# Recurrent time mixing, channel mixing and a top-4 mixture of experts layer

A Trainium2 kernel in raw Bass, and a series of changes to it. Each change is traced through the code, then its result is given.

The mix phase runs 16 tiles of 512 tokens through a pipeline in which step t works on tiles t, t - 1 and t - 2 and scatters the rows of tile t - 3. Each engine has its own instruction stream, and counted semaphores alone order them. Weights are split into float32r high and low parts, most of them in an SBUF arena of two halves of 65536 bytes, which the expert weights overwrite once the last tile has used them. DVE and PE rank each token's four experts, and Pool scatters the rows into per-expert lists in DRAM, with an overflow area for lists that are full. The expert phase then processes the lists in units of 128 rows, and the combine phase adds the gated results to the residual.

## The inputs

The reference program's inputs, by name, type and shape:

~~~text
L0_attn_x: float32 [8, 1024, 256]
L0_attn_ln1_g: float32 [256]
L0_attn_ln1_b: float32 [256]
L0_attn_ln2_g: float32 [256]
L0_attn_ln2_b: float32 [256]
L0_attn_Wr: float32 [256, 256]
L0_attn_Ww: float32 [256, 256]
L0_attn_Wk: float32 [256, 256]
L0_attn_Wv: float32 [256, 256]
L0_attn_Wo: float32 [256, 256]
L0_attn_time_decay: float32 [256]
L0_attn_time_first: float32 [256]
L0_attn_Wkey: float32 [1024, 256]
L0_attn_Wval: float32 [256, 1024]
L0_attn_Wrec: float32 [256, 256]
L0_ffn_expert_sel: float32 [32, 256]
L0_ffn_keys: float32 [32, 256, 128]
L0_ffn_values: float32 [32, 128, 256]
~~~

## The kernel

This version passes the check below. Parts that the changes do not touch are left out, as marked.

~~~python
from contextlib import ExitStack
import numpy as np
import concourse.bass as bass
from concourse import mybir
F32 = mybir.dt.float32
F32R = mybir.dt.float32r
BF16 = mybir.dt.bfloat16
U32 = mybir.dt.uint32
I32 = mybir.dt.int32
ALU = mybir.AluOpType
ACT = mybir.ActivationFunctionType
AX_X = mybir.AxisListType.X
P = 128
LN_EPS = 1e-5
WKV_EPS = 1e-8
B, S, D, F = 8, 1024, 256, 1024
E, DE, TOPK = 32, 128, 4
N = B * S
TILE = 512
NT = N // TILE
J = TILE // P
KD = D // P
KF = F // P
assert S == 2 * TILE and D == 256
ROW = D + TOPK
BLOCK = 256
SUB = BLOCK // P
MAIN = N - TILE
LIST = MAIN + BLOCK
OVERFLOW = E * LIST
EMPTY = OVERFLOW + TOPK * TILE
LIST_ROWS = EMPTY + BLOCK
assert (TOPK + 1) * (MAIN + 1) > N * TOPK
RING = 8
UNIT = P
UNITS = -(-((N * TOPK - E) // UNIT + E) // (SUB * RING)) * SUB * RING
NSTEPS = UNITS // SUB
NBLOCKS = UNITS
OUT_ROWS = N * TOPK
W = KD * DE + D
LOADS = 8
ROUND_FIRST, SPLIT_FIRST = 3, 4
FILLS = 4
RESID_PIECES = 4
RESID_PIECE = N // P // RESID_PIECES
PART = E // LOADS
SPACED = 2 * OUT_ROWS
C_IDENT, C_TRI, C_EXPERT, C_LIST, C_OUTROW, C_BLOCK = 0, 128, 256, 288, 320, 336
C_END = C_BLOCK + UNITS
def after(eng, sem, count):
    if isinstance(count, int) and count <= 0:
        return
    eng.wait_ge(sem, count)
def program(nc, x, w_time, w_out, w_rec, w_key, w_val, ln_params, decay_in, sel_in, expert_in,
            consts_in, out, lists, expert_rows, residual):
    with ExitStack() as whole:
        def sem(name):
            return whole.enter_context(nc.semaphore(name))
        def keep(name, shape, dt=F32):
            return whole.enter_context(nc.sbuf_tensor(name, shape, dt))
# ... lines 61 to 69 left out
        HALF = E * W * 4
# ... lines 71 to 89 left out
def mix_phase(nc, mix, sem, g):
# ... lines 91 to 98 left out
    def sb(name, shape, dt=F32):
        return mix.enter_context(nc.sbuf_tensor(name, shape, dt))
    taken = [0, 0]
    def shared(half, name, shape, dt=F32R):
        start = taken[half]
        taken[half] += int(np.prod(shape)) * 4
        assert taken[half] <= g["HALF"]
        return nc.alloc_sbuf_tensor_at(name, [P] + shape, dt, offset=g["arena_at"] + half * g["HALF"] + start)
    def parts(half, name, shape):
        hi = shared(half, f"{name}_hi", shape)
        start = taken[half]
        lo = shared(half, f"{name}_lo", shape)
        raw = nc.alloc_sbuf_tensor_at(f"{name}_raw", [P] + shape, F32,
                                      offset=g["arena_at"] + half * g["HALF"] + start)
        return hi, lo, raw
    LO_ROW, BIAS_ROWS = 32, P
    wt_hi, wt_lo, raw_t = parts(1, "wt", [4, KD, D])
    wo_hi, wo_lo, raw_o = parts(1, "wo", [KD, D])
    wk_hi, wk_lo, raw_k = parts(0, "wk", [KD, F])
    wv_hi, wv_lo, raw_v = parts(0, "wv", [KF, D])
    wr_hi, wr_lo = (sb(f"wr_{h}", [P, KD, D], F32R) for h in ("hi", "lo"))
    raw_r = nc.alloc_sbuf_tensor_at("wr_raw", [P, KD, D], F32, offset=g["arena_at"] + g["HALF"] - KD * D * 4)
    rec_bias = sb("rec_bias", [BIAS_ROWS, D], F32R)
# ... lines 122 to 139 left out
    KRING = 4
# ... lines 141 to 175 left out
    slot_f = sb("slot_f", [P, J * TOPK])
    slot = sb("slot", [P, 2, J * TOPK], U32)
    out_row = sb("out_row", [P, J, TOPK])
    expert = sb("expert", [P, J, TOPK])
    full_before = sb("full_before", [P, E])
    shift = sb("shift", [P, E])
    over = ksq[:, 3, 0:J * E].rearrange("p (j e) -> p j e", j=J)
    blocks_i = sb("blocks_i", [P, E], I32)
    blocks = sb("blocks", [P, E])
    upto = sb("upto", [P, E])
    diag = ksq[0:E, 2, 0:3 * E].rearrange("e (c f) -> e c f", c=3)
    column = sb("column", [E, 3])
    passed = sb("passed", [E, UNITS], BF16)
# ... lines 189 to 191 left out
    ps = mix.enter_context(nc.psum_tensor("ps", [P, 8, 512], F32))
    TR, PR, VAL, MISC = 0, 2, 4, 6
    PLAN = PR
    def per(n):
        return [sem(s) for s in n.split()]
    x_loaded = per("x_loaded_even x_loaded_odd")
# ... lines 198 to 215 left out
    rs_ready = per("rs1_ready rs2_ready rs3_ready")
    ln_step = per("ln1_step ln2_step ln3_step")
    over_done, area_cleared, eg_exp = per("over_done area_cleared eg_exp")
    plan_step, plan_counts, filled, experts_rounded, experts_split = per(
        "plan_step plan_counts filled experts_rounded experts_split")
    experts_loaded = [sem(f"experts_loaded_{n}") for n in range(LOADS)]
    den2_ready, yprod_ready, xx_ready, placed_ready, scattered_q = per(
        "den2_ready yprod_ready xx_ready placed_ready scattered_q")
    def settled_on(eng, s, count):
        if isinstance(count, int):
            eng.wait_ge(s, count)
        else:
            with eng.register() as value:
                eng.reg_mov(value, count)
                eng.wait_ge(setup_v, 1)
                eng.wait_ge(s, value)
    def landed(eng, sems, p, pair, back, each=1):
        after(eng, sems[(p - back) % 2], 16 * each * (pair + (p - back) // 2 + 1))
    STEPS = NT + 3
    OUTPUTS_AT, RANKS_AT, ROUTE_AT = 4, 2, 5
# ... lines 236 to 239 left out
    def run(eng, step):
        for t in range(4):
            step(t, t % 2, t // 2)
        with eng.Fori(2, NT // 2 - 1) as pair:
            step(2 * pair, 0, pair)
            step(2 * pair + 1, 1, pair)
        for t in range(NT - 2, STEPS):
            step(t, t % 2, t // 2)
    def part(n):
        return slice(n * PART, (n + 1) * PART)
    def fill(eng, first, end):
        eng.wait_ge(plan_counts, 1)
        for e in range(first, end, FILLS):
            _, at = nc.values_load_multi_w_load_instructions(
                fill_row[0:1, e:e + FILLS], engines=(eng.engine,), min_val=0, max_val=OVERFLOW - UNIT)
            for row in at:
                eng.dma_start(lists[bass.ds(row, UNIT), :], zeros[:]).then_inc(filled, 16)
        eng.wait_ge(filled, 16 * E)
    with nc.Block() as block:
        @block.sync
        def _(sp):
            sp.dma_start(x_sb[:, 0], x[0:TILE, :].rearrange("(j p) d -> p j d", p=P)).then_inc(x_loaded[0], 16)
            for name, to, source in (("decay", decay[:], "decay_in"), ("ln", ln[:], "ln_params"),
                                     ("t", raw_t[:], "w_time"), ("consts", consts[:], "consts_in"),
                                     ("o", raw_o[:], "w_out"), ("k", raw_k[:], "w_key"),
                                     ("r", raw_r[:], "w_rec"), ("v", raw_v[:], "w_val"),
                                     ("sel", sel[:], "sel_in")):
                sp.dma_start(to, g[source]).then_inc(loaded[name], 16)
            sp.wait_ge(setup_v, 1)
            for row in range(OVERFLOW, LIST_ROWS, UNIT):
                sp.dma_start(lists[row:row + UNIT, :], zeros[:]).then_inc(area_cleared, 16)
            def step(t, p, pair):
                has_t, has_u, has_v, has_next, _ = stages(t)
                if has_next:
                    after(sp, xx_ready, t)
                    sp.dma_start(x_sb[:, 1 - p], x[bass.ds((t + 1) * TILE, TILE), :]
                                 .rearrange("(j p) d -> p j d", p=P)).then_inc(x_loaded[1 - p], 16)
                if has_v:
                    after(sp, x1_ready, t - 1)
                    sp.dma_start(residual[bass.ds((t - 2) * TILE, TILE), :]
                                 .rearrange("(j p) d -> p j d", p=P), xp[:, p]).then_inc(x1_stored[p], 16)
                if isinstance(t, int) and t == NT:
                    sp.wait_ge(o_ready, NT)
                    sp.wait_ge(xp_ready, NT)
                    sp.wait_ge(t2_ready, 2 * NT)
                    for n in range(LOADS):
                        sp.dma_start(experts_raw[:, part(n), :], g["expert_in"][:, part(n), :]
                                     ).then_inc(experts_loaded[n], 16)
            run(sp, step)
            fill(sp, 0, E // 2)
            for stored in x1_stored:
                sp.wait_ge(stored, 16 * NT // 2)
        @block.tensor
        def _(pe):
# ... lines 294 to 297 left out
            def passes(bank, w_parts, x_parts, n_k, ready):
# ... lines 299 to 305 left out
                mm.then_inc(ready, 1)
            def t1(tile, q):
                after(pe, xn1_ready, tile + 1)
                after(pe, xn2t_ready, 2 * tile - 2)
                after(pe, rank_used, tile - 3)
                after(pe, eg_exp, tile - 2)
                for k in range(KD):
                    transposes(TR, xn1[:, q], k, t1_ready)
            def step(t, p, pair):
                has_t, has_u, has_v, has_next, _ = stages(t)
                U, V = t - 1, t - 2
# ... lines 317 to 321 left out
                        for k in range(KD):
                            transposes(TR, xn2, k, t2_ready)
                if isinstance(t, int) and t == 0:
                    pe.wait_ge(loaded["ln"], 16)
                    pe.wait_ge(loaded["t"], 16)
                    for m in range(8):
                        for k in range(KD):
                            mm = pe.matmul(ps[:, MISC, m:m + 1], raw_t[:, m // 2, k, (m % 2) * P:(m % 2 + 1) * P],
                                           ln[:, 1, k:k + 1], start=k == 0, stop=k == KD - 1)
                    mm.then_inc(bias_done, 1)
                    pe.wait_ge(loaded["consts"], 16)
                    t1(t, 0)
                    pe.wait_ge(split_lo, 1)
                if has_t:
                    for m in range(8):
                        if m == 0:
                            after(pe, xn1t_ready, 2 * t + 2)
                            after(pe, kr_ready, KF * (t - 1) - 1)
# ... lines 340 to 354 left out
                if isinstance(t, int) and t == 0:
                    pe.wait_ge(loaded["k"], 16)
                    for m in range(KF):
                        for k in range(KD):
                            pe.matmul(ps[:, MISC + 1, D + m:D + m + 1], raw_k[:, k, m * P:(m + 1) * P],
                                      ln[:, 3, k:k + 1], start=k == 0, stop=k == KD - 1)
                    pe.wait_ge(loaded["r"], 16)
                    for k in range(KD):
                        mm = pe.matmul(ps[0:BIAS_ROWS, MISC + 1, 0:D], bias_columns[:, k, :], raw_r[:, k, :],
# ... lines 364 to 490 left out
        def _(act):
# ... lines 492 to 495 left out
            def ln_apply(n, dst, src, tile, ready):
                act.wait_ge(rs_ready[n], tile + 1)
                for j in range(J):
                    ins = act.activation(dst[:, j, 0:D], src[:, j, :], ACT.Identity, scale=rs[:, n, j:j + 1],
                                         bias=shift_n[:, n, j:j + 1])
                ins.then_inc(ready, 1)
            def step(t, p, pair):
                has_t, has_u, has_v, has_next, _ = stages(t)
                U, V = t - 1, t - 2
                last = isinstance(t, int) and V == NT - 1
                if isinstance(t, int) and t == 0:
                    act.wait_ge(loaded["decay"], 16)
                    act.activation(decay[:], decay[:], ACT.Exp)
                    act.wait_ge(loaded["ln"], 16)
                    act.wait_ge(loaded["t"], 16)
                    for k in range(KD):
                        ins = act.activation(wt_hi[:, :, k, :], raw_t[:, :, k, :], ACT.Identity,
                                             scale=ln[:, 0, k:k + 1])
                    ins.then_inc(split_hi, 1)
                    act.wait_ge(x_loaded[0], 16)
                    ln_apply(0, xn1[:, 0], x_sb[:, 0], t, xn1_ready)
                    hi1(t)
                    act.wait_ge(loaded["o"], 16)
                    act.activation(wo_hi[:], raw_o[:], ACT.Copy).then_inc(split_hi, 1)
                    act.wait_ge(setup_v, 4)
                if has_t:
# ... lines 522 to 539 left out
                def relu(m):
                    if has_u:
                        act.wait_ge(key_ready, KF * U + m + 1)
                        if m >= KRING:
                            act.wait_ge(khi_ready, KF * U + m + 1 - KRING)
                        act.activation(kr[:, m % KRING, :], ps[:, PR + m % 2, :], ACT.Relu,
                                       bias=bias_k[:, m:m + 1]).then_inc(kr_ready, 1)
                def square(m):
                    if has_u:
                        act.wait_ge(kr_ready, KF * U + m + 1)
                        after(act, klo_ready, KF * U + m + 1 - KRING)
                        act.activation(ksq[:, m % KRING, :], kr[:, m % KRING, :], ACT.Square).then_inc(ksq_ready, 1)
                        act.activation(k_hi[:, m, :], kr[:, m % KRING, :], ACT.Square).then_inc(khi_ready, 1)
# ... lines 553 to 557 left out
                                       scale=-1.0).then_inc(eg_exp, 1)
                        act.wait_ge(eg_exp, V + 1)
                        act.activation(eg[:], eg[:], ACT.Identity, bias=ones_f[:, 0:1]).then_inc(eg_ready, 1)
                relu(0)
                relu(1)
                if last:
                    round_experts(0, ROUND_FIRST)
                if has_v:
                    landed(act, scattered, p, pair, 4, J * TOPK)
                    ln_apply(2, rows[:, p], xp[:, p], V, x3_ready)
                square(0)
                relu(2)
                if has_t:
                    for m in range(KD):
                        act.wait_ge(den_ready, 2 * t + m + 1)
                        act.activation(u[:, m, :], den[:, m, :], ACT.Identity, scale=2.0,
                                       bias=two_eps[:]).then_inc(den2_ready, 1)
                square(1)
                relu(3)
                if has_v:
                    for k in range(KD):
                        act.wait_ge(t3_ready, 2 * V + k + 1)
                        act.activation(x3t[:, k, :], ps[:, MISC + k, :], ACT.Copy).then_inc(x3t_ready, 1)
                if last:
                    round_experts(ROUND_FIRST, SPLIT_FIRST)
                relu(4)
                square(2)
                relu(5)
                square(3)
                exponentials()
                relu(6)
# ... lines 589 to 593 left out
                if has_u:
# ... lines 595 to 597 left out
                    for h in range(2):
                        ins = act.activation(th_c[:, 2 * h:2 * h + 2, :],
                                             ps[:, MISC + h, :].rearrange("p (j d) -> p j d", j=2),
                                             ACT.Tanh, scale=0.5)
                    ins.then_inc(thc_ready, 1)
                if has_next:
                    hi1(t + 1)
                def y_high():
                    if has_t:
                        for m in range(KD):
                            act.wait_ge(yprod_ready, 2 * t + m + 1)
                            act.activation(y_hi[:, m, :], th_r[:, m, :], ACT.Copy).then_inc(yhi_ready, 1)
                opening = isinstance(t, int) and t == NT - 1
# ... lines 611 to 617 left out
                if isinstance(t, int) and t == 0:
                    for n, (hi, raw) in enumerate(((wk_hi, raw_k), (wr_hi, raw_r), (wv_hi, raw_v))):
                        act.wait_ge(folded, n + 1)
                        act.activation(hi[:], raw[:], ACT.Copy).then_inc(split_hi, 1)
                if last:
                    round_experts(SPLIT_FIRST, LOADS)
            def round_experts(first, end):
                act.wait_ge(val_ready, NT)
                for n in range(first, end):
                    act.wait_ge(experts_loaded[n], 16)
                    act.activation(experts_w[:, 0, part(n), :], experts_raw[:, part(n), :],
                                   ACT.Copy).then_inc(experts_rounded, 1)
# ... lines 630 to 632 left out
        def _(dve):
            def settled(s, n):
                settled_on(dve, s, n)
            def ln_stats(n, src, tile):
                after(dve, rs_ready[n], tile)
                for j in range(J):
                    ins = dve.bn_stats(stats[:, n, j, :], src[:, j, :])
                ins.then_inc(stats_ready[n], 1)
            def ln_aggr(n, tile):
                settled(stats_ready[n], tile + 1)
                for j in range(J):
                    ins = dve.bn_aggr(mv[:, n, j, :], stats[:, n, j, :])
                ins.then_inc(mv_ready[n], 1)
            def lo1(tile):
                for k in range(KD):
                    dve.wait_ge(hi1_ready, 2 * tile + k + 1)
                    dve.tensor_tensor(xn1t_lo[:, k, :], ps[:, TR + k, :], xn1t_hi[:, k, :].bitcast(F32),
                                      ALU.subtract).then_inc(xn1t_ready, 1)
            def split(hi, lo, raw, n):
                dve.wait_ge(split_hi, n + 1)
                dve.tensor_tensor(lo[:], raw[:], hi[:].bitcast(F32),
                                  ALU.subtract).then_inc(split_lo, 1)
            def split_experts(first, end):
                for n in range(first, end):
                    dve.wait_ge(experts_rounded, n + 1)
                    dve.tensor_tensor(experts_w[:, 1, part(n), :], experts_raw[:, part(n), :],
                                      experts_w[:, 0, part(n), :].bitcast(F32),
                                      ALU.subtract).then_inc(experts_split, 1)
            def first_norm_stats(tile, q):
                ln_stats(0, x_sb[:, q], tile)
                ln_aggr(0, tile)
            def step(t, p, pair):
                has_t, has_u, has_v, has_next, _ = stages(t)
                U, V = t - 1, t - 2
                opening, closing = (isinstance(t, int) and t == n for n in (NT - 1, NT))
                if isinstance(t, int) and t == 0:
                    dve.memset(minus_half[:], -0.5)
                    dve.memset(two_eps[:], 2.0 * WKV_EPS)
                    dve.memset(ones_f[:], 1.0)
                    dve.memset(zeros[:], 0.0).then_inc(setup_v, 1)
                    dve.wait_ge(x_loaded[0], 16)
                    first_norm_stats(t, 0)
                    dve.wait_ge(setup_v, 1)
                    dve.tensor_copy(ones_bf[:], ones_f[:])
                    dve.tensor_copy(ones_rows[:], ones_f[0:BIAS_ROWS, :])
                    dve.tensor_copy(bias_columns[:], zeros[:, 0:KD * BIAS_ROWS].rearrange("p (k h) -> p k h", k=KD)
                                    ).then_inc(setup_v, 1)
                    dve.wait_ge(bias_done, 1)
                    dve.wait_ge(loaded["ln"], 16)
                    dve.tensor_copy(bias_t[:], ps[:, MISC, 0:8]).then_inc(setup_v, 1)
                    dve.wait_ge(setup_v, 2)
                    for row in (0, LO_ROW):
                        dve.tensor_copy(bias_columns[:, :, row], ln[:, 3, :])
                    dve.wait_ge(setup_v, 3)
                    dve.tensor_scalar(bias_t[:, 2:4], bias_t[:, 2:4], 0.5, None, ALU.mult).then_inc(setup_v, 1)
                    dve.wait_ge(loaded["consts"], 16)
                    dve.tensor_copy(tri_bf[:], consts[:, C_TRI:C_TRI + P])
                    dve.tensor_copy(list_end[:], consts[:, C_LIST:C_LIST + E])
                    dve.tensor_copy(out_row[:], consts[:, C_OUTROW:C_OUTROW + J * TOPK]
                                    .rearrange("p (j k) -> p j k", j=J))
                    dve.wait_ge(split_hi, 1)
                    for k in range(KD):
                        ins = dve.scalar_tensor_tensor(wt_lo[:, :, k, :], raw_t[:, :, k, :], ln[:, 0, k:k + 1],
                                                       wt_hi[:, :, k, :].bitcast(F32), ALU.mult, ALU.subtract)
                    ins.then_inc(split_lo, 1)
                    lo1(t)
                    split(wo_hi, wo_lo, raw_o, 1)
                if has_u:
                    dve.wait_ge(o_ready, U + 1)
                    landed(dve, x1_stored, p, pair, 3)
                    after(dve, x3_ready, U - 1)
                    for j in range(J):
                        ins = dve.scalar_tensor_tensor(
                            xp[:, 1 - p, j, :], xn1[:, 1 - p, j, :], ratio[:, 1 - p, j:j + 1],
                            ps[:, MISC + j // 2, (j % 2) * D:(j % 2 + 1) * D], ALU.mult, ALU.add)
                    ins.then_inc(xp_ready, 1)
                    dve.wait_ge(xp_ready, U + 1)
                    ln_stats(1, xp[:, 1 - p], U)
# ... lines 711 to 714 left out
                if has_v:
                    dve.wait_ge(thc_ready, V + 1)
                    dve.wait_ge(val_ready, V + 1)
                    for h in range(2):
                        part = th_c[:, 2 * h:2 * h + 2, :].rearrange("p j d -> p (j d)")
                        ins = dve.scalar_tensor_tensor(part, part, 1.0, ps[:, VAL + h, :], ALU.add, ALU.mult)
                    ins.then_inc(cm_ready, 1)
                    dve.wait_ge(xx_ready, V + 1)
                    dve.wait_ge(cm_ready, V + 1)
                    dve.tensor_tensor(xp[:, p], xp[:, p], th_c[:], ALU.add).then_inc(x1_ready, 1)
# ... lines 725 to 727 left out
                if has_t:
                    for m in range(KD):
                        dve.wait_ge(u_ready, 2 * t + m + 1)
                        dve.wait_ge(proj_ready, 8 * t + m + 5)
                        dve.tensor_tensor(u[:, m, :], ps[:, PR + m, :], u[:, m, :],
                                          ALU.subtract).then_inc(ku_ready, 1)
                if has_u:
                    for k in range(KD):
                        dve.wait_ge(hi2_ready, 2 * U + k + 1)
                        dve.tensor_tensor(xn2t_lo[:, k, :], ps[:, TR + k, :], xn2t_hi[:, k, :].bitcast(F32),
                                          ALU.subtract).then_inc(xn2t_ready, 1)
                if has_t:
                    for m in range(KD):
# ... lines 741 to 744 left out
                if isinstance(t, int) and V == NT - 1:
                    dve.wait_ge(rs_ready[2], NT)
                    split_experts(0, SPLIT_FIRST)
                def k_rest(m):
                    if has_u:
                        dve.wait_ge(ksq_ready, KF * U + m + 1)
                        dve.wait_ge(khi_ready, KF * U + m + 1)
                        dve.tensor_tensor(k_lo[:, m, :], ksq[:, m % KRING, :], k_hi[:, m, :].bitcast(F32),
                                          ALU.subtract).then_inc(klo_ready, 1)
                def scan(which, buf, m, before, ready):
                    if not has_t:
# ... lines 756 to 814 left out
                if isinstance(t, int) and t == 0:
# ... lines 816 to 821 left out
                    for raw in (raw_k, raw_r):
                        for k in range(KD):
                            ins = dve.tensor_scalar(raw[:, k, :], raw[:, k, :], ln[:, 2, k:k + 1], None, ALU.mult)
                        ins.then_inc(folded, 1)
                    dve.wait_ge(loaded["v"], 16)
                    dve.tensor_scalar(raw_v[:], raw_v[:], 0.5, None, ALU.mult).then_inc(folded, 1)
                if has_v and not opening:
                    route_slots(t, p, pair, V)
            RS = 6
            def route(t, p, pair, V):
# ... lines 832 to 836 left out
                for j in range(J):
                    ins = dve.max(top8[:, j, :], gate[:, j, :])
                ins.then_inc(route_step, 1)
                settled(route_step, RS * V + 2)
                for j in range(J):
                    ins = dve.max_index(top8_at[:, j, :], top8[:, j, :], gate[:, j, :])
                ins.then_inc(route_step, 1)
                dve.tensor_copy(gates[:, bass.ds(V * J, J), :], top8[:, :, 0:TOPK])
                after_route(3)
# ... lines 846 to 862 left out
            def route_slots(t, p, pair, V):
                dve.wait_ge(rank_ready, V + 1)
                dve.tensor_tensor(place[:], ps[:, TR, 0:J * E].rearrange("p (j e) -> p j e", j=J),
                                  list_end[:].unsqueeze(1).broadcast_to([P, J, E]),
                                  ALU.add).then_inc(place_ready, 1)
                dve.wait_ge(place_ready, V + 1)
                dve.tensor_tensor(list_end[:], ps[:, TR, J * E:(J + 1) * E], list_end[:],
                                  ALU.add).then_inc(rank_used, 1)
                if isinstance(t, int) and V == NT - 1:
                    overflow()
                dve.wait_ge(placed_ready, V + 1)
                dve.tensor_reduce(slot_f[:], chosen[:], AX_X, ALU.add).then_inc(place_summed, 1)
                dve.wait_ge(place_summed, V + 1)
                landed(dve, scattered, p, pair, 4, J * TOPK)
                dve.tensor_copy(slot[:, p, :], slot_f[:]).then_inc(slot_ready, 1)
            def overflow():
                n = [0]
                def chained(ins):
                    n[0] += 1
                    ins.then_inc(over_step, 1)
                    dve.wait_ge(over_step, n[0])
                first = consts[:, C_LIST:C_LIST + E]
                dve.wait_ge(rank_used, NT)
                chained(dve.tensor_tensor(count[:], list_end[:], first, ALU.subtract))
                chained(dve.tensor_scalar(upto[:], count[:], float(MAIN), None, ALU.min))
                dve.tensor_tensor(fill_row[:], upto[:], first, ALU.add).then_inc(plan_counts, 1)
                chained(dve.tensor_scalar(full[:], count[:], float(MAIN), None, ALU.is_gt))
                chained(dve.tensor_tensor_scan(full_before[:], zeros[:, 0:E], full[:], 0.0, ALU.add, ALU.add))
                chained(dve.tensor_tensor(full_before[:], full_before[:], full[:], ALU.subtract))
                chained(dve.tensor_scalar(shift[:], full_before[:], float(TILE), float(OVERFLOW - MAIN),
                                          ALU.mult, ALU.add))
                chained(dve.tensor_tensor(shift[:], shift[:], first, ALU.subtract))
                dve.wait_ge(place_ready, NT)
                chained(dve.tensor_tensor(over[:], place[:], first.unsqueeze(1).broadcast_to([P, J, E]),
                                          ALU.subtract))
                chained(dve.tensor_scalar(over[:], over[:], float(MAIN), None, ALU.is_ge))
                chained(dve.tensor_tensor(over[:], over[:], shift[:].unsqueeze(1).broadcast_to([P, J, E]),
                                          ALU.mult))
                dve.tensor_tensor(place[:], place[:], over[:], ALU.add).then_inc(over_done, 1)
            def make_plan():
                n = [0]
                def chained(ins):
                    n[0] += 1
                    ins.then_inc(plan_step, 1)
                    dve.wait_ge(plan_step, n[0])
                dve.wait_ge(plan_counts, 1)
                chained(dve.tensor_scalar(blocks_i[:], count[:], float(UNIT - 1), None, ALU.add))
                chained(dve.tensor_scalar(blocks_i[:], blocks_i[:], UNIT.bit_length() - 1, None,
                                          ALU.logical_shift_right))
                chained(dve.tensor_copy(blocks[:], blocks_i[:]))
                chained(dve.tensor_tensor_scan(upto[:], zeros[:, 0:E], blocks[:], 0.0, ALU.add, ALU.add))
                for c, row in enumerate((upto, blocks, full)):
                    chained(dve.tensor_tensor(diag[:, c, :], row[0:E, :], ident[0:E, 0:E], ALU.mult))
                chained(dve.tensor_reduce(column[:], diag[:], AX_X, ALU.add))
                dve.tensor_scalar(passed[:], consts[0:E, C_BLOCK:C_END], column[:, 0:1], None, ALU.is_ge)
                dve.tensor_scalar(spread[:, 0, :], ones_bf[0:E, :], column[:, 1:2], None, ALU.mult)
                dve.tensor_scalar(spread[:, 1, :], ones_bf[0:E, :], column[:, 2:3], None,
                                  ALU.mult).then_inc(plan_counts, 1)
                dve.wait_ge(plan_counts, 3)
                dve.tensor_copy(pe_[:], ps[:, PLAN, 0:UNITS])
                dve.tensor_tensor(pb[:], consts[:, C_BLOCK:C_END], ps[:, PLAN + 1, 0:UNITS], ALU.subtract)
                chained(dve.tensor_copy(pf[:], ps[:, PLAN + 2, 0:UNITS]))
                chained(dve.tensor_scalar(plan_mark[:], pe_[:], 1.0, float(SPACED), ALU.add, ALU.mult))
                chained(dve.tensor_scalar(plan_expert[:], pe_[:], float(E - 1), None, ALU.min))
                chained(dve.tensor_scalar(pt[:], pe_[:], float(LIST), None, ALU.mult))
                chained(dve.scalar_tensor_tensor(pr[:], pb[:], float(UNIT), pt[:], ALU.mult, ALU.add))
                chained(dve.scalar_tensor_tensor(pt[:], pf[:], float(TILE), pt[:], ALU.mult, ALU.subtract))
                chained(dve.tensor_scalar(pt[:], pt[:], float(OVERFLOW - MAIN), None, ALU.add))
                chained(dve.scalar_tensor_tensor(pt[:], pb[:], float(MAIN // UNIT), pt[:], ALU.is_ge, ALU.mult))
                chained(dve.tensor_tensor(pr[:], pr[:], pt[:], ALU.add))
                chained(dve.tensor_scalar(pt[:], pr[:], -1.0, float(EMPTY), ALU.mult, ALU.add))
                chained(dve.scalar_tensor_tensor(pt[:], pe_[:], float(E), pt[:], ALU.is_ge, ALU.mult))
                dve.tensor_tensor(plan_row[:], pr[:], pt[:], ALU.add).then_inc(plan_ready, 1)
            over_step = sem("over_step")
            place_summed = sem("place_summed")
            run(dve, step)
            make_plan()
            split_experts(SPLIT_FIRST, LOADS)
        @block.gpsimd
        def _(pool):
            def ln_scale(n, tile):
                settled_on(pool, mv_ready[n], tile + 1)
                pool.tensor_scalar(ln_a[:, n, :], mv[:, n, :, 1], LN_EPS, 1.0, ALU.add,
                                   ALU.mult).then_inc(ln_step[n], 1)
                pool.tensor_scalar(minus_mean[:, n, :], mv[:, n, :, 0], 0.0, -1.0, ALU.add, ALU.mult)
                pool.wait_ge(ln_step[n], LN * tile + 1)
                pool.tensor_tensor(rs[:, n, :], ln_a[:, n, :], minus_half[:], ALU.pow).then_inc(ln_step[n], 1)
                pool.wait_ge(ln_step[n], LN * tile + 2)
                pool.tensor_tensor(shift_n[:, n, :], minus_mean[:, n, :], rs[:, n, :],
                                   ALU.mult).then_inc(rs_ready[n], 1)
            LN = 2
            L0 = 7
            def ln0_scale(tile, q):
# ... lines 956 to 974 left out
                pool.tensor_tensor(shift_n[:, 0, :], minus_mean[:, 0, :], rs[:, 0, :],
                                   ALU.mult).then_inc(rs_ready[0], 1)
            def split(n, hi, lo, raw):
                pool.wait_ge(split_hi, n + 3)
                pool.tensor_tensor(lo[:], raw[:], hi[:].bitcast(F32), ALU.subtract).then_inc(split_rest, 1)
            def scatter(t, q, first, last):
                if not stages(t)[4]:
                    return
                if first == 0:
                    if isinstance(t, int) and t == NT + 2:
                        pool.wait_ge(area_cleared, 16 * (LIST_ROWS - OVERFLOW) // UNIT)
                    settled_on(pool, slot_ready, t - 2)
                for n in range(first, last):
                    pool.indirect_dma_start(
                        lists, bass.IndirectOffsetOnAxis(ap=slot[:, q, n:n + 1], axis=0),
                        rows[:, q, n // TOPK, :], None).then_inc(scattered[q], 16)
            def step(t, p, pair):
                has_t, has_u, has_v, has_next, _ = stages(t)
                U, V = t - 1, t - 2
                if isinstance(t, int) and t == 0:
                    ln0_scale(t, 0)
                opening, closing, ending = (isinstance(t, int) and t == n for n in (NT - 1, NT, NT + 1))
                def places(tile):
                    pool.wait_ge(place_ready, tile + 1)
                    if isinstance(tile, int) and tile == NT - 1:
                        pool.wait_ge(over_done, 1)
                    pool.tensor_tensor(chosen[:].rearrange("p (j k) e -> p j k e", j=J),
                                       chosen[:].rearrange("p (j k) e -> p j k e", j=J),
                                       place[:].unsqueeze(2).broadcast_to([P, J, TOPK, E]),
                                       ALU.mult).then_inc(placed_ready, 1)
                if has_u:
                    ln_scale(1, U)
                    if isinstance(t, int) and U == 0:
                        split(1, wr_hi, wr_lo, raw_r)
                        split(2, wv_hi, wv_lo, raw_v)
                if closing:
                    places(V - 1)
                ahead = 6 if ending else 2
                scatter(t, 1 - p, 0, ahead)
                if has_u:
                    pool.wait_ge(xn2_ready, U + 1)
                    pool.tensor_tensor(xp[:, 1 - p], xp[:, 1 - p], x_sb[:, 1 - p], ALU.add).then_inc(xx_ready, 1)
                if has_v:
                    if not isinstance(V, int) or V > 0:
                        settled_on(pool, x3_ready, V)
                    ln_scale(2, V)
                scatter(t, 1 - p, ahead, 6)
                if has_next:
                    ln0_scale(t + 1, 1 - p)
                scatter(t, 1 - p, 6, 10)
                if has_t:
                    for m in range(KD):
                        pool.wait_ge(thn_ready, 2 * t + m + 1)
                        pool.wait_ge(rden_ready, 2 * t + m + 1)
                        pool.tensor_tensor(th_r[:, m, :], th_r[:, m, :], u[:, m, :],
                                           ALU.mult).then_inc(yprod_ready, 1)
                scatter(t, 1 - p, 10, 16)
                if isinstance(t, int) and t == 0:
                    split(0, wk_hi, wk_lo, raw_k)
                if has_v and not opening:
                    places(V)
            run(pool, step)
            for done in scattered:
                pool.wait_ge(done, 16 * NT // 2 * J * TOPK)
def expert_phase(nc, scope, sem, g):
    ident, plan_ready = g["ident"], g["plan_ready"]
    plan_expert, plan_row, plan_mark = g["plan_expert"], g["plan_row"], g["plan_mark"]
    lists, expert_rows = g["lists"], g["expert_rows"]
    resid, residual, resid_loaded = g["resid"], g["residual"], g["resid_loaded"]
    def sb(name, shape, dt=F32):
        return scope.enter_context(nc.sbuf_tensor(name, shape, dt))
    def sems(name, n):
        return [sem(f"{name}_{i}") for i in range(n)]
    w = g["experts_w"]
    SLOTS = RING // 2
    H_LAG, Y_LAG = 2, 4
    HBANKS, YBANKS = 2, 2
# ... lines 1052 to 1058 left out
    ps = scope.enter_context(nc.psum_tensor("ps2", [P, 8, 512], F32))
    XT, H, Y = 0, SLOTS, SLOTS + HBANKS
# ... lines 1061 to 1073 left out
    def expert_of(eng, unit):
        return eng.value_load(plan_expert[0:1, bass.ds(unit, 1)], min_val=0, max_val=E - 1)
# ... lines 1076 to 1079 left out
    def enters(i):
        return not isinstance(i, int) or i < NSTEPS
    def lagging(i, lag):
        return not isinstance(i, int) or lag <= i < NSTEPS + lag
    def settled_on(eng, s, n, also=None):
        if isinstance(n, int):
            eng.wait_ge(s, n)
            if also:
                eng.wait_ge(also, n)
        else:
            with eng.register() as value:
                eng.reg_mov(value, n)
                eng.wait_ge(plan_ready, 1)
                eng.wait_ge(s, value)
                if also:
                    eng.wait_ge(also, value)
    with nc.Block() as block:
        @block.sync
        def _(sp):
            def step(i, r, ring):
                at = of_units(sp, plan_row, i, LIST_ROWS - UNIT)
                after(sp, x_ready, i - SLOTS + 1)
                for s, row in enumerate(at):
                    sp.dma_start(xr[:, r % SLOTS, s, :], lists[bass.ds(row, UNIT), :]
                                 ).then_inc(rows_loaded[r % SLOTS], 16)
            loop(sp, step)
            sp.wait_ge(y_done, NSTEPS)
            for n in range(RESID_PIECES):
                groups = slice(n * RESID_PIECE, (n + 1) * RESID_PIECE)
                sp.dma_start(resid[:, groups, :], residual[n * RESID_PIECE * P:(n + 1) * RESID_PIECE * P, :]
                             .rearrange("(g p) d -> p g d", p=P)).then_inc(resid_loaded[n > 0], 16)
# ... lines 1111 to 1214 left out
        def _(pool):
            def step(i, r, ring):
                settled_on(pool, ycopy_ready, i + 1, dest_ready)
                for s in range(SUB):
                    pool.indirect_dma_start(
                        expert_rows, bass.IndirectOffsetOnAxis(ap=dest[:, r, s:s + 1], axis=0), y[:, r, s, :],
                        None, bounds_check=OUT_ROWS - 1, oob_is_err=False).then_inc(sent[r], 16)
            loop(pool, step)
            for r in range(RING):
                pool.wait_ge(sent[r], 16 * SUB * NSTEPS // RING)
def combine_phase(nc, scope, sem, g):
    gates, expert_rows, resid, out = g["gates"], g["expert_rows"], g["resid"], g["out"]
    resid_loaded = g["resid_loaded"]
    GROUPS = 2
    STEPS = N // P // GROUPS
    DEPTH = 8
    ye = scope.enter_context(nc.sbuf_tensor("ye", [P, DEPTH, GROUPS, TOPK, D], F32))
# ... lines 1232 to 1234 left out
    ADDS = TOPK * GROUPS
# ... lines 1236 to 1244 left out
        def _(sp):
            def step(i, r, ring):
                tokens = GROUPS * P
                after(sp, sum_step, ADDS * (i - DEPTH + 1))
                sp.dma_start(ye[:, r], expert_rows[bass.ds(i * (tokens * TOPK), tokens * TOPK), :]
                             .rearrange("(g p k) d -> p g k d", p=P, k=TOPK)).then_inc(ye_loaded[r], 16)
            loop(sp, step)
        @block.vector
        def _(dve):
            def step(i, r, ring):
                if r == 0:
                    first = isinstance(ring, int) and ring == 0
                    dve.wait_ge(resid_loaded[not first], 16 if first else 16 * (RESID_PIECES - 1))
                dve.wait_ge(ye_loaded[r], 16 * (ring + 1))
                for k in range(TOPK):
                    for j in range(GROUPS):
                        if k > 0:
                            dve.wait_ge(sum_step, ADDS * i + (k - 1) * GROUPS + j + 1)
                        acc = resid[:, bass.ds(i * GROUPS + j, 1), :].rearrange("p a d -> p (a d)")
                        dve.scalar_tensor_tensor(
                            acc, ye[:, r, j, k, :],
                            gates[:, bass.ds(i * GROUPS + j, 1), k:k + 1].rearrange("p a b -> p (a b)"),
                            acc, ALU.mult, ALU.add).then_inc(sum_step, 1)
            loop(dve, step)
        @block.scalar
        def _(act):
            def step(i, r, ring):
                act.wait_ge(sum_step, ADDS * (i + 1))
                act.dma_start(out[bass.ds(i * (GROUPS * P), GROUPS * P), :].rearrange("(g p) d -> p g d", p=P),
                              resid[:, bass.ds(i * GROUPS, GROUPS), :]).then_inc(stored, 16)
            loop(act, step)
            act.wait_ge(stored, 16 * STEPS)
def kernel(**inputs):
# ... lines 1278 to 1307 left out
    for name, v in laid.items():
        arrays[f"in_{name}"] = np.ascontiguousarray(v)
        args[name] = nc.dram_tensor(f"in_{name}", v.shape, mybir.dt.from_np(v.dtype), kind="ExternalInput").ap()
    args["out"] = nc.dram_tensor("out_dram", (N, D), F32, kind="ExternalOutput").ap()
    args["lists"] = nc.dram_tensor("lists", (LIST_ROWS, ROW), F32, kind="Internal").ap()
    args["expert_rows"] = nc.dram_tensor("expert_rows", (N * TOPK, D), F32, kind="Internal").ap()
    args["residual"] = nc.dram_tensor("residual", (N, D), F32, kind="Internal").ap()
# ... lines 1315 to 1318 left out
~~~

## The check

Each version is built for the chip and then run in the instruction-level simulator with its race detector on. The run must end, and the outputs must be finite and agree with the reference within bounds. A version can fail by a data race (a PSUM bank conflict among them), a semaphore race, a deadlock, NaN or inf, wrong values, a read of memory that it has not written, or a refusal by the build. The simulator fills memory that was never written with NaN and refuses most reads of bytes that still belong to an earlier tile.

## Change 1, to the kernel above

~~~diff
--- before.py
+++ after.py
@@ -112,7 +112,9 @@
                                       offset=g["arena_at"] + half * g["HALF"] + start)
         return hi, lo, raw
     LO_ROW, BIAS_ROWS = 32, P
-    wt_hi, wt_lo, raw_t = parts(1, "wt", [4, KD, D])
+    wt_hi, wt_lo = (shared(1, f"wt_{h}", [4, KD, D]) for h in ("hi", "lo"))
+    raw_t = nc.alloc_sbuf_tensor_at("wt_raw", [P, 4, KD, D], F32,
+                                    offset=g["arena_at"] + g["HALF"] - 5 * KD * D * 4)
     wo_hi, wo_lo, raw_o = parts(1, "wo", [KD, D])
     wk_hi, wk_lo, raw_k = parts(0, "wk", [KD, F])
     wv_hi, wv_lo, raw_v = parts(0, "wv", [KF, D])
@@ -325,12 +327,13 @@
                     pe.wait_ge(loaded["ln"], 16)
                     pe.wait_ge(loaded["t"], 16)
                     for m in range(8):
+                        if m == 5:
+                            pe.wait_ge(loaded["consts"], 16)
+                            t1(t, 0)
                         for k in range(KD):
                             mm = pe.matmul(ps[:, MISC, m:m + 1], raw_t[:, m // 2, k, (m % 2) * P:(m % 2 + 1) * P],
                                            ln[:, 1, k:k + 1], start=k == 0, stop=k == KD - 1)
                     mm.then_inc(bias_done, 1)
-                    pe.wait_ge(loaded["consts"], 16)
-                    t1(t, 0)
                     pe.wait_ge(split_lo, 1)
                 if has_t:
                     for m in range(8):
@@ -677,8 +680,15 @@
                     dve.tensor_copy(ones_rows[:], ones_f[0:BIAS_ROWS, :])
                     dve.tensor_copy(bias_columns[:], zeros[:, 0:KD * BIAS_ROWS].rearrange("p (k h) -> p k h", k=KD)
                                     ).then_inc(setup_v, 1)
+                    dve.wait_ge(loaded["ln"], 16)
+                    dve.wait_ge(loaded["t"], 16)
+                    dve.wait_ge(split_hi, 1)
+                    for k in range(KD):
+                        ins = dve.scalar_tensor_tensor(wt_lo[:, :, k, :], raw_t[:, :, k, :], ln[:, 0, k:k + 1],
+                                                       wt_hi[:, :, k, :].bitcast(F32), ALU.mult, ALU.subtract)
+                    ins.then_inc(split_lo, 1)
+                    lo1(t)
                     dve.wait_ge(bias_done, 1)
-                    dve.wait_ge(loaded["ln"], 16)
                     dve.tensor_copy(bias_t[:], ps[:, MISC, 0:8]).then_inc(setup_v, 1)
                     dve.wait_ge(setup_v, 2)
                     for row in (0, LO_ROW):
@@ -690,12 +700,6 @@
                     dve.tensor_copy(list_end[:], consts[:, C_LIST:C_LIST + E])
                     dve.tensor_copy(out_row[:], consts[:, C_OUTROW:C_OUTROW + J * TOPK]
                                     .rearrange("p (j k) -> p j k", j=J))
-                    dve.wait_ge(split_hi, 1)
-                    for k in range(KD):
-                        ins = dve.scalar_tensor_tensor(wt_lo[:, :, k, :], raw_t[:, :, k, :], ln[:, 0, k:k + 1],
-                                                       wt_hi[:, :, k, :].bitcast(F32), ALU.mult, ALU.subtract)
-                    ins.then_inc(split_lo, 1)
-                    lo1(t)
                     split(wo_hi, wo_lo, raw_o, 1)
                 if has_u:
                     dve.wait_ge(o_ready, U + 1)
~~~

The change moves `raw_t` from the bytes of `wt_lo` to its own place in the first half, issues `t1(t, 0)` inside the bias loop, and computes `wt_lo` before the wait on `bias_done`. Two things are to be checked: whether `raw_t` shares no bytes with any tensor in use while it is read, and whether the waits on `xn1_ready`, `hi1_ready` and `bias_done` can all be met in the new order.

`raw_t` holds 4 * KD * D = 2048 floats, 8192 bytes per partition. Its offset in the first half is 65536 - 10240 = 55296, so it ends at 63488, where `raw_r` begins. The `parts` calls for `wk` and `wv` fill that half from 0 to 32768, and `wt_lo` stays in the second half. Expert weights come no earlier than SP's loads at `t == NT`, behind `sp.wait_ge(o_ready, NT)`, and `round_experts` writes behind `act.wait_ge(val_ready, NT)`. PE may therefore read `raw_t` while DVE writes `wt_lo`.

DVE issues `first_norm_stats(t, 0)` before the moved lines, so Pool can raise `rs_ready[0]`. ACT raises `split_hi` and then `xn1_ready` with no wait on the moved lines. PE closes bias groups 0 to 4 with `stop`, and `t1` then waits for `xn1_ready` 1; its other three counts are negative. `loaded["consts"]` comes from a DMA that SP issues without waiting. `t1_ready` lets `hi1` supply the two `hi1_ready` counts of `lo1(t)`. PE finishes groups 5 to 7 without DVE and raises `bias_done`, so every wait is met.

Verdict: it passes the check.

Result: the version passed the check.

## Change 2, on top of change 1

This one passes the check and is taken as given; a later change starts from it.

~~~diff
--- before.py
+++ after.py
@@ -1011,10 +1011,7 @@
                     if isinstance(t, int) and U == 0:
                         split(1, wr_hi, wr_lo, raw_r)
                         split(2, wv_hi, wv_lo, raw_v)
-                if closing:
-                    places(V - 1)
-                ahead = 6 if ending else 2
-                scatter(t, 1 - p, 0, ahead)
+                scatter(t, 1 - p, 0, 2)
                 if has_u:
                     pool.wait_ge(xn2_ready, U + 1)
                     pool.tensor_tensor(xp[:, 1 - p], xp[:, 1 - p], x_sb[:, 1 - p], ALU.add).then_inc(xx_ready, 1)
@@ -1022,7 +1019,7 @@
                     if not isinstance(V, int) or V > 0:
                         settled_on(pool, x3_ready, V)
                     ln_scale(2, V)
-                scatter(t, 1 - p, ahead, 6)
+                scatter(t, 1 - p, 2, 6)
                 if has_next:
                     ln0_scale(t + 1, 1 - p)
                 scatter(t, 1 - p, 6, 10)
@@ -1035,8 +1032,14 @@
                 scatter(t, 1 - p, 10, 16)
                 if isinstance(t, int) and t == 0:
                     split(0, wk_hi, wk_lo, raw_k)
-                if has_v and not opening:
-                    places(V)
+                if has_v:
+                    pool.wait_ge(place_ready, V + 1)
+                    if isinstance(t, int) and V == NT - 1:
+                        pool.wait_ge(over_done, 1)
+                    pool.tensor_tensor(chosen[:].rearrange("p (j k) e -> p j k e", j=J),
+                                       chosen[:].rearrange("p (j k) e -> p j k e", j=J),
+                                       place[:].unsqueeze(2).broadcast_to([P, J, TOPK, E]),
+                                       ALU.mult).then_inc(placed_ready, 1)
             run(pool, step)
             for done in scattered:
                 pool.wait_ge(done, 16 * NT // 2 * J * TOPK)
~~~

## Change 3, to the kernel above

~~~diff
--- before.py
+++ after.py
@@ -30,7 +30,7 @@
 OVERFLOW = E * LIST
 EMPTY = OVERFLOW + TOPK * TILE
 LIST_ROWS = EMPTY + BLOCK
-assert (TOPK + 1) * (MAIN + 1) > N * TOPK
+assert (TOPK + 1) * (MAIN - TILE + 1) > MAIN * TOPK
 RING = 8
 UNIT = P
 UNITS = -(-((N * TOPK - E) // UNIT + E) // (SUB * RING)) * SUB * RING
@@ -40,6 +40,7 @@
 W = KD * DE + D
 LOADS = 8
 ROUND_FIRST, SPLIT_FIRST = 3, 4
+HELD = 8
 FILLS = 4
 RESID_PIECES = 4
 RESID_PIECE = N // P // RESID_PIECES
@@ -179,6 +180,7 @@
     expert = sb("expert", [P, J, TOPK])
     full_before = sb("full_before", [P, E])
     shift = sb("shift", [P, E])
+    full_from = sb("full_from", [P, E])
     over = ksq[:, 3, 0:J * E].rearrange("p (j e) -> p j e", j=J)
     blocks_i = sb("blocks_i", [P, E], I32)
     blocks = sb("blocks", [P, E])
@@ -875,30 +877,47 @@
                 dve.wait_ge(place_summed, V + 1)
                 landed(dve, scattered, p, pair, 4, J * TOPK)
                 dve.tensor_copy(slot[:, p, :], slot_f[:]).then_inc(slot_ready, 1)
-            def overflow():
+                if isinstance(t, int) and V == NT - 2:
+                    overflow_homes()
+                if isinstance(t, int) and V == NT - 1:
+                    list_ends()
+            def over_chain():
                 n = [0]
                 def chained(ins):
                     n[0] += 1
                     ins.then_inc(over_step, 1)
                     dve.wait_ge(over_step, n[0])
+                return chained
+            chained_over = over_chain()
+            def overflow_homes():
+                first = consts[:, C_LIST:C_LIST + E]
+                dve.wait_ge(rank_used, NT - 1)
+                dve.tensor_scalar(full_from[:], first, float(MAIN), None, ALU.add)
+                chained_over(dve.tensor_tensor(count[:], list_end[:], first, ALU.subtract))
+                chained_over(dve.tensor_scalar(full[:], count[:], float(MAIN - TILE), None, ALU.is_gt))
+                chained_over(dve.tensor_tensor_scan(full_before[:], zeros[:, 0:E], full[:], 0.0, ALU.add, ALU.add))
+                chained_over(dve.tensor_tensor(full_before[:], full_before[:], full[:], ALU.subtract))
+                chained_over(dve.tensor_scalar(shift[:], full_before[:], float(TILE), float(OVERFLOW - MAIN),
+                                               ALU.mult, ALU.add))
+                chained_over(dve.tensor_tensor(shift[:], shift[:], first, ALU.subtract))
+            def overflow():
+                dve.wait_ge(place_ready, NT)
+                chained_over(dve.tensor_tensor(over[:], place[:], full_from[:].unsqueeze(1).broadcast_to([P, J, E]),
+                                               ALU.is_ge))
+                chained_over(dve.tensor_tensor(over[:], over[:], shift[:].unsqueeze(1).broadcast_to([P, J, E]),
+                                               ALU.mult))
+                dve.tensor_tensor(place[:], place[:], over[:], ALU.add).then_inc(over_done, 1)
+                dve.wait_ge(over_done, 1)
+                dve.tensor_tensor(chosen[:].rearrange("p (j k) e -> p j k e", j=J),
+                                  chosen[:].rearrange("p (j k) e -> p j k e", j=J),
+                                  place[:].unsqueeze(2).broadcast_to([P, J, TOPK, E]),
+                                  ALU.mult).then_inc(placed_ready, 1)
+            def list_ends():
                 first = consts[:, C_LIST:C_LIST + E]
                 dve.wait_ge(rank_used, NT)
-                chained(dve.tensor_tensor(count[:], list_end[:], first, ALU.subtract))
-                chained(dve.tensor_scalar(upto[:], count[:], float(MAIN), None, ALU.min))
+                chained_over(dve.tensor_tensor(count[:], list_end[:], first, ALU.subtract))
+                chained_over(dve.tensor_scalar(upto[:], count[:], float(MAIN), None, ALU.min))
                 dve.tensor_tensor(fill_row[:], upto[:], first, ALU.add).then_inc(plan_counts, 1)
-                chained(dve.tensor_scalar(full[:], count[:], float(MAIN), None, ALU.is_gt))
-                chained(dve.tensor_tensor_scan(full_before[:], zeros[:, 0:E], full[:], 0.0, ALU.add, ALU.add))
-                chained(dve.tensor_tensor(full_before[:], full_before[:], full[:], ALU.subtract))
-                chained(dve.tensor_scalar(shift[:], full_before[:], float(TILE), float(OVERFLOW - MAIN),
-                                          ALU.mult, ALU.add))
-                chained(dve.tensor_tensor(shift[:], shift[:], first, ALU.subtract))
-                dve.wait_ge(place_ready, NT)
-                chained(dve.tensor_tensor(over[:], place[:], first.unsqueeze(1).broadcast_to([P, J, E]),
-                                          ALU.subtract))
-                chained(dve.tensor_scalar(over[:], over[:], float(MAIN), None, ALU.is_ge))
-                chained(dve.tensor_tensor(over[:], over[:], shift[:].unsqueeze(1).broadcast_to([P, J, E]),
-                                          ALU.mult))
-                dve.tensor_tensor(place[:], place[:], over[:], ALU.add).then_inc(over_done, 1)
             def make_plan():
                 n = [0]
                 def chained(ins):
@@ -937,6 +956,7 @@
             place_summed = sem("place_summed")
             run(dve, step)
             make_plan()
+            dve.wait_ge(scattered[1], 16 * (NT // 2 * J * TOPK - HELD))
             split_experts(SPLIT_FIRST, LOADS)
         @block.gpsimd
         def _(pool):
@@ -996,8 +1016,6 @@
                 opening, closing, ending = (isinstance(t, int) and t == n for n in (NT - 1, NT, NT + 1))
                 def places(tile):
                     pool.wait_ge(place_ready, tile + 1)
-                    if isinstance(tile, int) and tile == NT - 1:
-                        pool.wait_ge(over_done, 1)
                     pool.tensor_tensor(chosen[:].rearrange("p (j k) e -> p j k e", j=J),
                                        chosen[:].rearrange("p (j k) e -> p j k e", j=J),
                                        place[:].unsqueeze(2).broadcast_to([P, J, TOPK, E]),
@@ -1031,7 +1049,7 @@
                 scatter(t, 1 - p, 10, 16)
                 if isinstance(t, int) and t == 0:
                     split(0, wk_hi, wk_lo, raw_k)
-                if has_v and not opening:
+                if has_v and not opening and not (isinstance(V, int) and V == NT - 1):
                     places(V)
             run(pool, step)
             for done in scattered:
~~~

The change picks overflow homes one tile earlier, moves the last tile's `chosen` product to DVE, and holds the last `split_experts` on `scattered[1]`. Two things are to be checked: whether `full`, counted after NT - 1 tiles, covers every expert that overflows and fits the overflow area, and whether the `HELD` wait on `scattered[1]` can be met without work that depends on that `split_experts` call.

`full` marks experts whose count exceeds MAIN - TILE = 7168 after 15 tiles. A tile adds at most 512 tokens to one expert, so any expert that ends above MAIN = 7680 is marked. Fifteen tiles hold 30720 choices, and five marked experts would need 5 * 7169 = 35845. At most four are marked, and the 2048 overflow rows give each 512. This place holds.

The new wait is for 16 * (128 - 8) = 1920. Before DVE wrote tile 15's `slot`, `landed` required 16 * 16 * 7 = 1792 on `scattered[1]`. Step 18 then issues 16 indirect DMAs of 16 counts each, with no wait on that semaphore between them. None needs `split_experts`, so 1920 is reached. The Trainium skill, page "DMA: Bandwidth & Descriptors", states that DMAs sharing a semaphore can fill each other's counts. The 128 counts above 1792 can come from any of the sixteen, so the wait names no definite eight: a semaphore race. The kernel above runs this split without the wait, so on a chip only pacing would vary.

Verdict: it fails with a semaphore race.

Result: the version failed with a semaphore race.

~~~text
SemaphoreRace: DVE (I-5898) waits for semaphore $121 scattered_odd >= 1920, which can be met by Pool (I-6719) (incremented it to 1808), Pool (I-6722) (incremented it to 1824), Pool (I-6725) (incremented it to 1840), Pool (I-6728) (incremented it to 1856), Pool (I-6731) (incremented it to 1872), Pool (I-6734) (incremented it to 1888), Pool (I-6737) (incremented it to 1904), Pool (I-6740) (incremented it to 1920) and also by Pool (I-6743) (incremented it to 1936), Pool (I-6746) (incremented it to 1952), Pool (I-6749) (incremented it to 1968), Pool (I-6752) (incremented it to 1984), Pool (I-6755) (incremented it to 2000), Pool (I-6758) (incremented it to 2016), Pool (I-6761) (incremented it to 2032), Pool (I-6764) (incremented it to 2048): on hardware the wait may pass after either.
~~~

## Change 4, on top of change 2

~~~diff
--- before.py
+++ after.py
@@ -112,9 +112,7 @@
                                       offset=g["arena_at"] + half * g["HALF"] + start)
         return hi, lo, raw
     LO_ROW, BIAS_ROWS = 32, P
-    wt_hi, wt_lo = (shared(1, f"wt_{h}", [4, KD, D]) for h in ("hi", "lo"))
-    raw_t = nc.alloc_sbuf_tensor_at("wt_raw", [P, 4, KD, D], F32,
-                                    offset=g["arena_at"] + g["HALF"] - 5 * KD * D * 4)
+    wt_hi, wt_lo, raw_t = parts(1, "wt", [4, KD, D])
     wo_hi, wo_lo, raw_o = parts(1, "wo", [KD, D])
     wk_hi, wk_lo, raw_k = parts(0, "wk", [KD, F])
     wv_hi, wv_lo, raw_v = parts(0, "wv", [KF, D])
@@ -327,13 +325,12 @@
                     pe.wait_ge(loaded["ln"], 16)
                     pe.wait_ge(loaded["t"], 16)
                     for m in range(8):
-                        if m == 5:
-                            pe.wait_ge(loaded["consts"], 16)
-                            t1(t, 0)
                         for k in range(KD):
                             mm = pe.matmul(ps[:, MISC, m:m + 1], raw_t[:, m // 2, k, (m % 2) * P:(m % 2 + 1) * P],
                                            ln[:, 1, k:k + 1], start=k == 0, stop=k == KD - 1)
                     mm.then_inc(bias_done, 1)
+                    pe.wait_ge(loaded["consts"], 16)
+                    t1(t, 0)
                     pe.wait_ge(split_lo, 1)
                 if has_t:
                     for m in range(8):
@@ -680,15 +677,8 @@
                     dve.tensor_copy(ones_rows[:], ones_f[0:BIAS_ROWS, :])
                     dve.tensor_copy(bias_columns[:], zeros[:, 0:KD * BIAS_ROWS].rearrange("p (k h) -> p k h", k=KD)
                                     ).then_inc(setup_v, 1)
+                    dve.wait_ge(bias_done, 1)
                     dve.wait_ge(loaded["ln"], 16)
-                    dve.wait_ge(loaded["t"], 16)
-                    dve.wait_ge(split_hi, 1)
-                    for k in range(KD):
-                        ins = dve.scalar_tensor_tensor(wt_lo[:, :, k, :], raw_t[:, :, k, :], ln[:, 0, k:k + 1],
-                                                       wt_hi[:, :, k, :].bitcast(F32), ALU.mult, ALU.subtract)
-                    ins.then_inc(split_lo, 1)
-                    lo1(t)
-                    dve.wait_ge(bias_done, 1)
                     dve.tensor_copy(bias_t[:], ps[:, MISC, 0:8]).then_inc(setup_v, 1)
                     dve.wait_ge(setup_v, 2)
                     for row in (0, LO_ROW):
@@ -700,6 +690,12 @@
                     dve.tensor_copy(list_end[:], consts[:, C_LIST:C_LIST + E])
                     dve.tensor_copy(out_row[:], consts[:, C_OUTROW:C_OUTROW + J * TOPK]
                                     .rearrange("p (j k) -> p j k", j=J))
+                    dve.wait_ge(split_hi, 1)
+                    for k in range(KD):
+                        ins = dve.scalar_tensor_tensor(wt_lo[:, :, k, :], raw_t[:, :, k, :], ln[:, 0, k:k + 1],
+                                                       wt_hi[:, :, k, :].bitcast(F32), ALU.mult, ALU.subtract)
+                    ins.then_inc(split_lo, 1)
+                    lo1(t)
                     split(wo_hi, wo_lo, raw_o, 1)
                 if has_u:
                     dve.wait_ge(o_ready, U + 1)
~~~

The change puts `raw_t` back on the bytes of `wt_lo`, moves `t1(t, 0)` after the bias loop, and computes `wt_lo` after the wait on `bias_done`. Two things are to be checked: whether every PE and ACT read of `raw_t` finishes before DVE writes `wt_lo`, and whether `t1_ready`, `hi1_ready` and `split_lo` can all be reached in the restored order.

PE reads `raw_t` in 16 bias matmuls, and the last carries `mm.then_inc(bias_done, 1)`. ACT reads it in two activations for `wt_hi`, and the second raises `split_hi`. The Trainium skill, page "PSUM — Partial Sum Buffer", states that matmuls complete in program order and that ScalarE's queue is strictly FIFO. DVE passes `dve.wait_ge(bias_done, 1)` and `dve.wait_ge(split_hi, 1)` before it writes `wt_lo`, so both engines have finished. Each `scalar_tensor_tensor` reads slice `k` of `raw_t` and writes the same elements, which leaves slice 1 intact for the second.

PE's bias loop needs only `loaded["ln"]` and `loaded["t"]`, so `bias_done` comes first. `t1(t, 0)` then waits for `xn1_ready` 1. ACT raises it after `rs_ready[0]`, which rests on statistics that DVE issued before its `bias_done` wait. `t1_ready` lets `hi1` run and feed `lo1(t)`. DVE's copies in between need only `loaded["ln"]`, `setup_v` and `loaded["consts"]`. DVE raises `split_lo` ahead of `lo1(t)`, and PE waits for it only after `t1`, so no circle forms.

Verdict: it passes the check.

Result: the version passed the check.

## Change 5, to the kernel above

~~~diff
--- before.py
+++ after.py
@@ -561,7 +561,7 @@
                 relu(0)
                 relu(1)
                 if last:
-                    round_experts(0, ROUND_FIRST)
+                    round_experts(0, SPLIT_FIRST)
                 if has_v:
                     landed(act, scattered, p, pair, 4, J * TOPK)
                     ln_apply(2, rows[:, p], xp[:, p], V, x3_ready)
@@ -578,8 +578,6 @@
                     for k in range(KD):
                         act.wait_ge(t3_ready, 2 * V + k + 1)
                         act.activation(x3t[:, k, :], ps[:, MISC + k, :], ACT.Copy).then_inc(x3t_ready, 1)
-                if last:
-                    round_experts(ROUND_FIRST, SPLIT_FIRST)
                 relu(4)
                 square(2)
                 relu(5)
~~~

The change rounds expert piece 3 together with pieces 0 to 2, before the third norm is applied, instead of after the `x3t` copies. Two things are to be checked: whether the bytes of `experts_w[:, 0, part(3), :]` have no reader left once `val_ready` reaches `NT`, and whether `experts_loaded[3]` can reach 16 without anything ACT issues after that wait.

A piece is PART * W * 4 = 8192 bytes per partition, and `HALF` is exactly eight of them. In the first half `wk` takes 16384 bytes and `wv_hi` 8192, so piece 3 falls on `wv_lo`, whose bytes `raw_v` shares. ACT's copy and Pool's `split(2, wv_hi, wv_lo, raw_v)` read `raw_v` in steps 0 and 1; after that only PE's value products read here. `dve.wait_ge(val_ready, V + 1)` shows one count per tile. `round_experts` begins with `act.wait_ge(val_ready, NT)`, and PE's matmuls complete in program order, so the last reader is done.

SP issues all eight loads in step 16 with no wait between them, after `x1_ready` 15, `o_ready` 16, `xp_ready` 16 and `t2_ready` 32. Tile 15's value product needs its second norm, and so its `t2`, `xp` and `o` results. DVE issues the `x1_ready` add of tile 14 ahead of tile 15's `xn2t_lo`. All four precede `val_ready` 16, so `experts_loaded[3]` needs nothing that ACT issues afterwards. `experts_rounded` still counts pieces 0 to 3 in order.

Verdict: it passes the check.

Result: the version passed the check.

## Change 6, on top of change 1

~~~diff
--- before.py
+++ after.py
@@ -112,9 +112,7 @@
                                       offset=g["arena_at"] + half * g["HALF"] + start)
         return hi, lo, raw
     LO_ROW, BIAS_ROWS = 32, P
-    wt_hi, wt_lo = (shared(1, f"wt_{h}", [4, KD, D]) for h in ("hi", "lo"))
-    raw_t = nc.alloc_sbuf_tensor_at("wt_raw", [P, 4, KD, D], F32,
-                                    offset=g["arena_at"] + g["HALF"] - 5 * KD * D * 4)
+    wt_hi, wt_lo, raw_t = parts(1, "wt", [4, KD, D])
     wo_hi, wo_lo, raw_o = parts(1, "wo", [KD, D])
     wk_hi, wk_lo, raw_k = parts(0, "wk", [KD, F])
     wv_hi, wv_lo, raw_v = parts(0, "wv", [KF, D])
~~~

The change allocates `raw_t` on the bytes of `wt_lo` again, through `parts`, and leaves the instruction order of all engines as it is. Two things are to be checked: whether PE's bias matmuls have finished reading `raw_t` when DVE writes `wt_lo`, and whether ACT's reads of `raw_t` for `wt_hi` are complete before that write.

PE issues bias groups 0 to 4 and then, at `m == 5`, calls `t1(t, 0)`, which waits for `xn1_ready` 1. Groups 5 to 7 have still to read `raw_t[:, 2]` and `raw_t[:, 3]`. `parts` places `raw_t` at the start of `wt_lo`, so the two share all 8192 bytes. DVE waits for `loaded["ln"]`, `loaded["t"]` and `split_hi` 1 and then writes `wt_lo`; its `dve.wait_ge(bias_done, 1)` stands after those writes. ACT raises `split_hi` before it starts on `xn1`. DVE is thus released while PE still needs ACT's four activations for `xn1` and the transposes. When group 5 reads `raw_t`, the bytes belong to `wt_lo`, and the read is refused. On a chip the bias would be summed from low parts instead of weights.

ACT reads `raw_t` in two activations, and the second carries `ins.then_inc(split_hi, 1)`. ACT's queue is strictly FIFO and DVE waits for that count, so ACT's reads are complete. Only PE's are left unguarded.

Verdict: it reads memory that it has not written, or goes out of bounds.

Result: the version read memory that it had not written, or went out of bounds.

~~~text
RuntimeError: Attempt to read data for sbuf tensor wt_raw_53 (id: 23) accessed memory that's potentially conflicting with
  - wt_lo_52 (line 106, 
~~~
